# A change to a kernel

A Trainium2 kernel in raw Bass. Each change is traced through the code before it is run; then its result is given, and at the end why.

## The inputs

From the reference program:

~~~python
kernel_name = 'mk_sandwich_d4_jaxref_r4_fef1c5'
~~~

The reference program's inputs, by name, type and shape:

~~~text
L0_attn_x: float32 [8, 512, 256]
L0_attn_norm1_w: float32 [256]
L0_attn_norm2_w: float32 [256]
L0_attn_conv_w: float32 [256, 4]
L0_attn_conv_b: float32 [256]
L0_attn_wq: float32 [256, 256]
L0_attn_wk: float32 [256, 256]
L0_attn_wv: float32 [256, 256]
L0_attn_wb: float32 [256, 16]
L0_attn_wa: float32 [256, 16]
L0_attn_wo: float32 [256, 256]
L0_attn_wg: float32 [256, 691]
L0_attn_wu: float32 [256, 691]
L0_attn_wd: float32 [691, 256]
L0_ffn_router_w: float32 [256, 16]
L0_ffn_wg_r: float32 [16, 256, 64]
L0_ffn_wu_r: float32 [16, 256, 64]
L0_ffn_wd_r: float32 [16, 64, 256]
L0_ffn_wg_s: float32 [2, 256, 128]
L0_ffn_wu_s: float32 [2, 256, 128]
L0_ffn_wd_s: float32 [2, 128, 256]
L1_attn_fw_in_w: float32 [1024, 256]
L1_attn_fw_conv_w: float32 [512, 1, 4]
L1_attn_fw_conv_b: float32 [512]
L1_attn_fw_xproj_w: float32 [48, 512]
L1_attn_fw_dt_w: float32 [512, 16]
L1_attn_fw_dt_b: float32 [512]
L1_attn_fw_Alog: float32 [512, 16]
L1_attn_fw_Dp: float32 [512]
L1_attn_fw_out_w: float32 [256, 512]
L1_attn_bw_in_w: float32 [1024, 256]
L1_attn_bw_conv_w: float32 [512, 1, 4]
L1_attn_bw_conv_b: float32 [512]
L1_attn_bw_xproj_w: float32 [48, 512]
L1_attn_bw_dt_w: float32 [512, 16]
L1_attn_bw_dt_b: float32 [512]
L1_attn_bw_Alog: float32 [512, 16]
L1_attn_bw_Dp: float32 [512]
L1_attn_bw_out_w: float32 [256, 512]
L1_attn_proj_w: float32 [256, 512]
L1_attn_proj_b: float32 [256]
L1_attn_ln_w: float32 [256]
L1_attn_ln_b: float32 [256]
L1_ffn_router_w: float32 [8, 256]
L1_ffn_w1: float32 [8, 512, 256]
L1_ffn_w2: float32 [8, 256, 512]
L2_attn_W_hash: float32 [256, 16]
L2_attn_W_q: float32 [256, 256]
L2_attn_b_q: float32 [256]
L2_attn_W_v: float32 [256, 256]
L2_attn_b_v: float32 [256]
L2_attn_W_o: float32 [256, 256]
L2_attn_b_o: float32 [256]
L2_ffn_CB: float32 [256, 256]
L2_ffn_SCB: float32 [256]
L2_ffn_bias: float32 [256]
L3_attn_w_attn: float32 [256, 768]
L3_attn_w_proj: float32 [256, 256]
L3_attn_decay_raw: float32 [16]
L3_ffn_w_freq_real: float32 [256, 256]
L3_ffn_w_freq_imag: float32 [256, 256]
L3_ffn_bias: float32 [256]
~~~

## The kernel

This version passes the check below. Parts that the changes do not touch are left out, as marked.

~~~python
from contextlib import ExitStack
import numpy as np
import concourse.bass as bass
from concourse import mybir
F32 = mybir.dt.float32
BF16 = mybir.dt.bfloat16
I32 = mybir.dt.int32
U32 = mybir.dt.uint32
ALU = mybir.AluOpType
ACT = mybir.ActivationFunctionType
AX = mybir.AxisListType
P = 128
BATCH, SEQ, DIM = 8, 512, 256
TPB = SEQ // P
NT = BATCH * TPB
KC = DIM // P
# ... lines 17 to 27 left out
    def link(self, ins):
        self.mark(ins)
        self.wait()
# ... lines 31 to 52 left out
        sb = lambda name, shape, dt=F32: ctx.enter_context(nc.sbuf_tensor(name, shape, dt))
        self.X = sb("X", [P, NT, DIM])
        self.ident = sb("ident", [P, P])
# ... lines 56 to 69 left out
    chain.mark(dve.scalar_tensor_tensor(out=y, in0=t, scalar=1.5, in1=y, op0=ALU.subtract, op1=ALU.mult))
# ... lines 71 to 78 left out
def norm_stage(dve, chain, core, tiles, stage, eps=LN_EPS):
# ... lines 80 to 101 left out
        last = dve.tensor_scalar(xn[:, j, :], tiles[j], core.mv[:, j, 0:1], core.rs[:, 0, j:j + 1], ALU.subtract, ALU.mult)
# ... lines 103 to 106 left out
def back_stage(dve, chain, core, b, y, stage, y_read=None):
# ... lines 108 to 112 left out
        last = dve.tensor_scalar(core.tmp[:, j, :], y[:, j, :], core.mv[:, j, 0:1], core.rs[:, 0, j:j + 1],
                                 ALU.subtract, ALU.mult)
# ... lines 115 to 122 left out
def back(dve, chain, core, b, y, y_read=None):
# ... lines 124 to 134 left out
    core.first_loaded, core.x_loaded = (ctx.enter_context(nc.semaphore(n)) for n in ("first_loaded", "x_loaded"))
# ... lines 136 to 152 left out
def epilogue(core, out_dram, rows=range(BATCH)):
# ... lines 154 to 160 left out
def delta_project(core, qkv, gates, conv_w_dram, conv_b_dram, norm_w_dram, w_dram):
    nc = core.nc
    name = "proj"
    K = conv_w_dram.shape[1]
    HEADS, HD = 16, 16
    QK = 2 * DIM
    with ExitStack() as ctx:
        sb = lambda n, shape, dt=F32: ctx.enter_context(nc.sbuf_tensor(f"{name}_{n}", shape, dt))
        ps = lambda n, shape: ctx.enter_context(nc.psum_tensor(f"{name}_{n}", shape, F32))
        sem = Signals(nc, ctx, name)
        xn = sb("xn", [P, TPB, DIM])
        xs = sb("xs", [P, KC, K - 1 + SEQ])
        conv = sb("conv", [P, KC, SEQ])
        xc = sb("xc", [P, KC, SEQ])
        cw, cb, nw = sb("cw", [P, KC, K]), sb("cb", [P, KC]), sb("nw", [P, KC])
# ... lines 176 to 182 left out
        loaded, consts = sem("loaded"), sem("consts")
        xn_ready, turned, xs_ready, conv_ready, xc_ready = (sem(n) for n in ("xn_ready", "turned", "xs_ready", "conv_ready", "xc_ready"))
# ... lines 185 to 259 left out
        def _(dve):
# ... lines 261 to 275 left out
            def convolve(b):
                dve.wait_ge(xs_ready, b + 1)
                wait_from(dve, xc_ready, b)
                for k in range(KC):
                    chain.mark(dve.tensor_scalar(conv[:, k, :], xs[:, k, K - 1:], cw[:, k, K - 1:K], cb[:, k:k + 1], ALU.mult, ALU.add))
                chain.wait()
                for tap in range(K - 1):
                    for k in range(KC):
                        ins = dve.scalar_tensor_tensor(out=conv[:, k, :], in0=xs[:, k, tap:tap + SEQ], scalar=cw[:, k, tap:tap + 1],
                                                       in1=conv[:, k, :], op0=ALU.mult, op1=ALU.add)
                        if tap == K - 2:
                            ins.then_inc(conv_ready, 1)
                        else:
                            chain.mark(ins)
                    if tap < K - 2:
                        chain.wait()
            def lengths(b):
# ... lines 293 to 296 left out
                for c in range(2):
                    part = qkv[:, :, c * HD:(c + 1) * HD, bass.ds(HEADS * b, HEADS)]
                    scale = norm[:, 0, :].rearrange("p (j c h) -> p j c h", j=TPB, c=2)[:, :, c, :]
# ... lines 300 to 324 left out
def delta_recurrence(core, qkv, gates):
    nc = core.nc
    name = "scan"
    HEADS, HD = 16, 16
    SPANS = SEQ // P
    GROUPS = 3 * HD // 4
    G = 4
    TURNS = P // G
    HALF = HD // 2
    with ExitStack() as ctx:
        sb = lambda n, shape, dt=F32: ctx.enter_context(nc.sbuf_tensor(f"{name}_{n}", shape, dt))
        ps = lambda n, shape: ctx.enter_context(nc.psum_tensor(f"{name}_{n}", shape, F32))
# ... lines 337 to 352 left out
        def _(pe):
            for s in range(SPANS):
                for g in range(PER):
                    n = PER * s + g
                    wait_from(pe, taken, n - 3)
                    for i in range(4):
                        if g < GROUPS:
                            src = qkv[:, s, g * 4 + i, :]
                        elif i < 2:
                            src = gates[:, s, i, :]
# ... lines 363 to 373 left out
        def _(act):
            for s in range(SPANS):
                wait_from(act, states_used, TURNS * s)
                for g in range(PER):
                    n = PER * s + g
                    act.wait_ge(sent, n + 1)
                    if g < GROUPS:
                        part, at = (1, 0, 2)[g // 4], g % 4 * 4
# ... lines 382 to 417 left out
        def _(dve):
            chain = Chain(dve, chain_dve)
            chain.mark(dve.memset(states[:, 2 * G - 1, :, :], 0.0))
            def span(s):
# ... lines 422 to 428 left out
                for t in range(P):
# ... lines 430 to 453 left out
                    for i, half in enumerate(halves):
                        after(5 + i)
                        ins = dve.scalar_tensor_tensor(out=states[:, now, half, :], in0=states[:, old, half, :],
# ... lines 457 to 465 left out
def delta_finish(core, o, wo_dram, norm_w_dram, wg_dram, wu_dram, wd_dram):
# ... lines 467 to 469 left out
    HEADS, HD = 16, 16
    I = wg_dram.shape[1]
    NB = -(-I // P)
    sizes = [min(P, I - P * m) for m in range(NB)]
    with ExitStack() as ctx:
        sb = lambda n, shape, dt=F32: ctx.enter_context(nc.sbuf_tensor(f"{name}_{n}", shape, dt))
        ps = lambda n, shape: ctx.enter_context(nc.psum_tensor(f"{name}_{n}", shape, F32))
        sem = Signals(nc, ctx, name)
        xn = sb("xn", [P, TPB, DIM])
# ... lines 479 to 483 left out
        act_g, mid = sb("act_g", [P, 2, SEQ]), sb("mid", [P, 2, SEQ])
# ... lines 485 to 489 left out
        py = ps("py", [P, TPB, DIM])
        loaded = sem("loaded")
        os_ready, o_sent, oT_ready, mix_ready, hn_ready, hn_sent, hnT_ready = (
            sem(n) for n in ("os_ready", "o_sent", "oT_ready", "mix_ready", "hn_ready", "hn_sent", "hnT_ready"))
        gu_ready, silu_ready, mid_ready, y_ready, y_read, chain_dve = (
# ... lines 495 to 505 left out
        LOADS = 16 * (4 + NB)
# ... lines 507 to 516 left out
        def _(pe):
# ... lines 518 to 531 left out
            def row(b, p, first=False, last=False, more=True):
                def up(m):
# ... lines 534 to 536 left out
                    for i, w in enumerate((wg, wu)):
                        for k in range(KC):
                            done = pe.matmul(pgu[0:sizes[m], m % 2, i, :], w[:, k, m * P:m * P + sizes[m]], hnT[:, p, k, :],
                                             start=k == 0, stop=k == KC - 1)
                    done.then_inc(gu_ready, 1)
                def down(m):
# ... lines 543 to 545 left out
                    for j in range(TPB):
                        done = pe.matmul(py[:, j, :], mid[0:sizes[m], m % 2, j * P:(j + 1) * P], wd[0:sizes[m], m, :],
# ... lines 548 to 591 left out
        def _(dve):
# ... lines 593 to 600 left out
            def normalise(b, p, part):
                own = h[:, p]
# ... lines 603 to 619 left out
                else:
# ... lines 621 to 623 left out
                    for j in range(TPB):
                        ins = dve.tensor_scalar(hn[:, j, :], own[:, j, :], rs[:, 0, j:j + 1], None, ALU.mult)
# ... lines 626 to 647 left out
def delta_layer(core, conv_w, conv_b, norm1_w, norm2_w, wqkvba, wo, wg, wu, wd):
    nc = core.nc
    with ExitStack() as ctx:
        qkv = ctx.enter_context(nc.sbuf_tensor("qkv", [P, TPB, 48, P], F32))
        gates = ctx.enter_context(nc.sbuf_tensor("gates", [P, TPB, 2, P], F32))
# ... lines 653 to 655 left out
def wait_from(eng, sem, value):
    if not isinstance(value, int) or value > 0:
        eng.wait_ge(sem, value)
def fused_moe_layer(core, router_dram, wg_dram, wu_dram, wd_dram, spread_dram):
    nc = core.nc
    E = router_dram.shape[1]
    NB = wg_dram.shape[1] // P
# ... lines 663 to 665 left out
    with ExitStack() as ctx:
        sb = lambda n, shape, dt=F32: ctx.enter_context(nc.sbuf_tensor(f"{name}_{n}", shape, dt))
        ps = lambda n, shape: ctx.enter_context(nc.psum_tensor(f"{name}_{n}", shape, F32))
        sem = Signals(nc, ctx, name)
        xn = sb("xn", [P, TPB, DIM])
        xT = sb("xT", [P, 2, KC, SEQ])
# ... lines 672 to 679 left out
        at = sb("at", [P, TPB, 8], U32)
# ... lines 681 to 690 left out
        py = ps("py", [P, TPB, DIM])
        router_loaded, loaded, consts = sem("router_loaded"), sem("loaded"), sem("consts")
        xn_ready, turned, xT_ready = sem("xn_ready"), sem("turned"), sem("xT_ready")
# ... lines 694 to 696 left out
        y_ready, y_read, chain_dve = sem("y_ready"), sem("y_read"), sem("chain_dve")
# ... lines 698 to 713 left out
        def _(pe):
# ... lines 715 to 735 left out
            def row(b, p, first=False, last=False, more=True):
# ... lines 737 to 747 left out
                def down(m):
# ... lines 749 to 751 left out
                    for j in range(TPB):
                        done = pe.matmul(py[:, j, :], hT[:, m % 2, j * P:(j + 1) * P], wd[:, m, :],
# ... lines 754 to 863 left out
def row_stats(dve, chain, core, first, end, ready):
    own = slice(first, end)
# ... lines 866 to 872 left out
    chain.mark(dve.tensor_scalar(v, core.row_mv[:, own, 1], LN_EPS, None, ALU.add))
    rsqrt(dve, chain, y, v, half, t)
    dve.sem_inc(ready, 1)
def finish_stage(dve, chain, core, b, y, rows, stage):
    tiles = [y[:, j, :] for j in range(TPB)]
    wide = lambda i: rows[:, i, :].unsqueeze(1).broadcast_to([P, TPB, DIM])
    chain.wait()
    if stage == 0:
        chain.mark(dve.tensor_tensor(y, y, wide(0), ALU.add))
    elif stage % NORM_STAGES:
        norm_stage(dve, chain, core, tiles, stage % NORM_STAGES - 1)
    else:
# ... lines 885 to 887 left out
        if stage == NORM_STAGES:
            chain.link(dve.tensor_tensor(y, y, wide(1), ALU.mult))
            chain.mark(dve.tensor_tensor(y, y, wide(2), ALU.add))
        else:
            xb = core.X[:, bass.ds(TPB * b, TPB), :]
            chain.mark(dve.tensor_tensor(xb, xb, y, ALU.add))
FINISH_STAGES = 2 * NORM_STAGES + 1
def finish(dve, chain, core, b, y, rows, stages=range(FINISH_STAGES)):
    for stage in stages:
        finish_stage(dve, chain, core, b, y, rows, stage)
def mamba_direction(core, name, flipped, c_dram, part_dram, w, proj_dram, post=None):
    nc = core.nc
    CI = w["Alog"].shape[0] // P
    N = w["Alog"].shape[1]
    R = w["dt_w"].shape[0]
    K = w["conv_w"].shape[1]
    XD = w["xproj_w"].shape[1]
    Q = 2
    NQ = N // Q
    STEPS = NQ * CI
    REUSE = 4
# ... lines 909 to 919 stand in the diff
        ps = lambda n, shape: ctx.enter_context(nc.psum_tensor(f"{name}_{n}", shape, F32))
        sem = Signals(nc, ctx, name)
        in_w, xproj_w, dt_w = sb("in_w", [P, KC, 2 * CI * P]), sb("xproj_w", [P, CI, XD]), sb("dt_w", [R, CI * P])
        out_w, proj = sb("out_w", [P, CI, DIM]), sb("proj", [P, KC, DIM])
# ... lines 924 to 929 stand in the diff
        parts = sb("parts", [P, 2, SEQ], BF16)
        e = sb("e", [P, CI, SEQ])
        rest = e[:, 0, :]
        delta, du = sb("delta", [P, 2, CI, SEQ]), sb("du", [P, 2, CI, SEQ])
# ... lines 934 to 940 stand in the diff
        if post:
            rows = sb("rows", [P, 3, DIM])
        B = ps("B", [P, 2, Q, SEQ])
# ... lines 944 to 956 stand in the diff
        LOADS, LATE_LOADS = 16 * 6, 16 * (4 + (3 if post else 0))
        def time(ap):
            return ap[:, ::-1] if flipped else ap
        def chunk_read_at(s):
            return [c for c in range(CI) if (NQ * (c + 1) - 1 + Y_LAG) % STEPS == s]
        def row_of_chunk(b, c):
            return b if NQ * (c + 1) - 1 + Y_LAG < STEPS else b - 1
        @block.sync
        def _(sp):
            for dst, src in ((alog, w["Alog"]), (in_w, w["in_w"]), (cw, w["conv_w"])):
                sp.dma_start(dst[:, :, :], src.rearrange("(k p) n -> p k n", p=P)).then_inc(loaded, 16)
            with nc.allow_non_contiguous_dma(reason="short vectors"):
                for i, n in enumerate(("conv_b", "dt_b", "Dp")):
                    sp.dma_start(vec[:, i, :], w[n].rearrange("(k p) -> p k", p=P)).then_inc(loaded, 16)
            for dst, src in ((xproj_w, w["xproj_w"]), (out_w, w["out_w"]), (proj, proj_dram)):
                sp.dma_start(dst[:, :, :], src.rearrange("(k p) n -> p k n", p=P)).then_inc(late_loaded, 16)
            sp.dma_start(dt_w[:, :], w["dt_w"]).then_inc(late_loaded, 16)
            if post:
                for i, v in enumerate(post):
                    sp.dma_start(rows[:, i, :], row_of(v).broadcast_to([P, DIM])).then_inc(late_loaded, 16)
            def store_c(b):
                sp.wait_ge(xd_copied, b + 1)
                sp.dma_start(c_dram[b % 2], xd[R:R + N, :]).then_inc(c_stored, 16)
            def row(b):
                sp.wait_ge(c_stored, 16 * (b + 1))
                for s in range(STEPS):
                    q = s % NQ
                    wait_from(sp, hc_ready, STEPS * b + s - RING + 1)
                    sp.dma_start(Cs[:, s % RING, :, :], c_dram[b % 2, Q * q:Q * q + Q, :].rearrange("(a n) t -> a (n t)", a=1)
                                 .broadcast_to([P, Q * SEQ])).then_inc(c_loaded[s % RING], 16)
# ... lines 987 to 1001 left out
            if post:
                sp.wait_ge(log_ready, BATCH)
                sp.dma_start(early, part_dram[:, 0:TPB, :]).then_inc(early_fetched, 16)
            sp.wait_ge(scanned, STEPS * BATCH)
# ... lines 1006 to 1010 left out
        def _(pe):
            def spread_b(b, p, s):
                if s == 0:
                    pe.wait_ge(low_ready, b + 1)
                wait_from(pe, scanned, STEPS * b + s - 1)
                for i in range(Q):
                    last = pe.matmul(B[:, s % 2, i, :], pick[:, Q * (s % NQ) + i, :], parts[:, p, :], start=True, stop=True)
                last.then_inc(b_sent, 1)
            def add_up(b, s):
                c, q = s // NQ, s % NQ
# ... lines 1021 to 1028 stand in the diff
                wait_from(pe, z_read, CI * b)
                transposes(pe, core, xn, pw, turned)
            def inner(b, p, c):
# ... lines 1032 to 1038 stand in the diff
            def gate(b, p, c):
                bank = 1 - c % 2
                if c < 2:
                    pe.wait_ge(dt_read, CI * (b + 1))
                    wait_from(pe, proj_read, 2 * (b - 2) + c + 1)
                else:
                    pe.wait_ge(z_read, CI * b + c - 1)
                for k in range(KC):
                    last = pe.matmul(pw[:, bank, :], in_w[:, k, (CI + c) * P:(CI + c + 1) * P], xT[:, p, k, :], start=k == 0, stop=k == KC - 1)
                last.then_inc(z_ready, 1)
            def xproj(b, p, half):
                pe.wait_ge(u_ready, b + 1)
                if half == 0:
                    wait_from(pe, cat_ready, KC * (b - 2) + 1)
                for c in range(CI // 2 * half, CI // 2 * (half + 1)):
                    last = pe.matmul(pw[0:XD, 0, :], xproj_w[:, c, :], u[:, p, c, :], start=c == 0, stop=c == CI - 1)
                if half == 1:
                    last.then_inc(xd_ready, 1)
            def dt(b, c):
                if c == 0:
                    pe.wait_ge(xd_copied, b + 1)
                    wait_from(pe, cat_ready, KC * (b - 1))
                elif c == 1:
                    pe.wait_ge(xd_read, b + 1)
                else:
                    pe.wait_ge(dt_read, CI * b + c - 1)
                pe.matmul(pw[:, 1 - c % 2, :], dt_w[:, c * P:(c + 1) * P], xd[0:R, :], start=True, stop=True).then_inc(dt_ready, 1)
# ... lines 1066 to 1080 stand in the diff
                bank = 1 - half
                pe.wait_ge(cat_ready, KC * (b + 1))
                if not last:
                    pe.wait_ge(dt_read, CI * (b + 2) + 3 + half)
                for j in (2 * half, 2 * half + 1):
                    for k in range(KC):
                        done = pe.matmul(pw[:, bank, j % 2 * DIM:(j % 2 + 1) * DIM], cat[:, k, j * P:(j + 1) * P], proj[:, k, :],
                                         start=k == 0, stop=k == KC - 1)
                done.then_inc(proj_ready, 1)
            def head(b, p, s):
                if s == PE_AT["turn"]:
                    turn_input(b)
                if s in PE_AT["xi"]:
                    inner(b, p, PE_AT["xi"].index(s))
                if s in PE_AT["xd"]:
                    xproj(b, p, PE_AT["xd"].index(s))
                for c in range(CI):
                    if s == PE_AT["dt"][c]:
                        dt(b, c)
                if s in PE_AT["z"]:
                    gate(b, p, PE_AT["z"].index(s))
            def tail(b, s, last=False):
                if s in PE_AT["out"]:
                    project_out(b, PE_AT["out"].index(s), last)
                if s in PE_AT["proj"]:
                    project(b, PE_AT["proj"].index(s), last)
            def row(b, p, first=False, last=False, more=True):
                for s in range(STEPS):
                    if s + 1 < STEPS:
                        spread_b(b, p, s + 1)
                    elif not last:
# ... lines 1112 to 1114 left out
                    elif not first:
                        add_up(b - 1, s - LAG + STEPS)
                    if not last:
                        head(b + 1, 1 - p, s)
                    if not first:
                        tail(b - 1, s, last)
            for s in range(STEPS):
                if s == PE_AT["xi"][0]:
                    pe.wait_ge(loaded, LOADS)
# ... lines 1124 to 1130 stand in the diff
                add_up(BATCH - 1, s)
            for s in range(STEPS):
                tail(BATCH - 1, s, True)
        @block.scalar
        def _(act):
            chain = Chain(act, chain_act)
            act.wait_ge(loaded, LOADS)
            chain.link(act.activation(A[:, :, :], alog[:, :, :], ACT.Exp))
            chain.link(act.activation(A[:, :, :], A[:, :, :], ACT.Copy, scale=-1.0))
            act.wait_ge(consts, 2)
            chain.restart()
            def decay(b, p, s):
                c, q = s // NQ, s % NQ
                if s == 0:
                    act.wait_ge(delta_ready, b + 1)
                wait_from(act, scanned, STEPS * b + s - RING + 1)
                for i in range(Q):
                    done = act.activation(dA[:, s % RING, i, 1:], delta[:, p, c, 1:], ACT.Exp, scale=A[:, c, Q * q + i:Q * q + i + 1])
                done.then_inc(dA_ready, 1)
            def head(b, p, s):
                if s == ACT_AT["xT"]:
                    act.wait_ge(turned, b + 1)
                    wait_from(act, x_ready, b - 1)
                    for k in range(KC):
                        last = act.activation(time(xT[:, p, k, :]), pw[:, k, :], ACT.Copy)
                    last.then_inc(xT_ready, 1)
                if s in ACT_AT["tap"]:
# ... lines 1158 to 1165 stand in the diff
                if s == ACT_AT["xd"]:
                    act.wait_ge(xd_ready, b + 1)
                    wait_from(act, c_stored, 16 * b)
                    wait_from(act, low_ready, b)
                    act.activation(xd[:, :], pw[0:XD, 0, :], ACT.Copy).then_inc(xd_copied, 1)
                    act.activation(parts[0:XD, p, :], pw[0:XD, 0, :], ACT.Copy).then_inc(xd_read, 1)
                if s == ACT_AT["mid"]:
                    act.wait_ge(high_less, b + 1)
                    act.activation(parts[64:XD, p, :], rest[64:XD, :], ACT.Copy).then_inc(mid_ready, 1)
                for c in range(CI):
                    if s == ACT_AT["dt"][c]:
                        act.wait_ge(dt_ready, CI * b + c + 1)
                        wait_from(act, g_ready, STEPS * (b - 1))
                        act.activation(du[:, p, c, :], pw[:, 1 - c % 2, :], ACT.Identity, bias=vec[:, 1, c:c + 1]).then_inc(dt_read, 1)
                if s == ACT_AT["abs"]:
                    act.wait_ge(dt_read, CI * b + CI)
                    act.wait_ge(low_ready, b + 1)
                    chain.mark(act.activation(e[:, :, :], du[:, p, :, :], ACT.Abs))
                if s == ACT_AT["exp"]:
                    chain.wait()
                    chain.mark(act.activation(e[:, :, :], e[:, :, :], ACT.Exp, scale=-1.0))
                if s == ACT_AT["w"]:
                    chain.wait()
                    act.activation(delta[:, p, :, :], e[:, :, :], ACT.Identity, bias=1.0).then_inc(w_ready, 1)
                if s == ACT_AT["ln"]:
                    act.wait_ge(rest_ready, b + 1)
                    act.activation(delta[:, p, :, :], delta[:, p, :, :], ACT.Ln).then_inc(ln_ready, 1)
# ... lines 1193 to 1199 stand in the diff
                    act.activation(sz[:, p, :, :], sz[:, p, :, :], ACT.Silu).then_inc(sz_ready, 1)
            def tail(b, p, last_row=False):
                if not last_row:
                    act.wait_ge(turned, b + 3)
                wait_from(act, proj_ready, 2 * b)
                for k in range(KC):
                    last = act.activation(cat[:, k, :], time(xT[:, p, k, :]), ACT.Copy)
                last.then_inc(x_ready, 1)
            def row(b, p, first=False, last=False, more=True):
                for s in range(STEPS):
                    if s + AHEAD < STEPS:
                        decay(b, p, s + AHEAD)
                    elif not last:
                        decay(b + 1, 1 - p, s + AHEAD - STEPS)
                    if s == ACT_AT["xT"] and not first:
                        tail(b - 1, 1 - p, last)
                    if not last:
                        head(b + 1, 1 - p, s)
                chain.restart()
            for s in range(STEPS):
                head(0, 0, s)
            chain.restart()
            for s in range(AHEAD):
                decay(0, 0, s)
            rows_in_order(row)
# ... lines 1225 to 1230 stand in the diff
                wait_from(pool, proj_ready, 2 * (b - 2))
                for j in range(TPB):
                    t = TPB * b + j
                    last = pool.tensor_scalar(xn[:, j, :], core.X[:, t, :], core.row_mv[:, t, 0:1], core.row_rs[:, 0, t:t + 1],
                                              ALU.subtract, ALU.mult)
                last.then_inc(xn_ready, 1)
            def split(b, p, s):
                pool.wait_ge(xd_read, b + 1)
                wait_from(pool, log_ready, b)
                pool.wait_ge(consts, 3)
                wait_from(pool, hc_ready, STEPS * (b - 1) + s + 1)
                pool.tensor_tensor(rest[64:XD, :], xd[64:XD, :], parts[64:XD, p, :], ALU.subtract).then_inc(high_less, 1)
                pool.wait_ge(high_less, b + 1)
            def split_low(b, p, s):
                pool.wait_ge(mid_ready, b + 1)
                wait_from(pool, hc_ready, STEPS * (b - 1) + s + 1)
                pool.tensor_tensor(parts[96:XD, p, :], rest[96:XD, :], parts[96:XD, p, :], ALU.subtract).then_inc(low_ready, 1)
                pool.wait_ge(low_ready, b + 1)
            def log1p(b, p):
                pool.wait_ge(ln_ready, b + 1)
                pool.tensor_tensor(delta[:, p, :, :], delta[:, p, :, :], e[:, :, :], ALU.subtract).then_inc(log_ready, 1)
            def drive(b, p, c):
                pool.wait_ge(delta_ready, b + 1)
# ... lines 1254 to 1259 stand in the diff
                    split_low(b, p, s)
                if s == POOL_AT["log"]:
# ... lines 1262 to 1282 stand in the diff
                        normalise(b + 2)
            normalise(0)
            pool.memset(dA[:, :, :, 0:1], 0.0).then_inc(consts, 1)
            pool.memset(parts[:, :, :], 0.0).then_inc(consts, 1)
            spread = lambda at: core.ident_bf[:, at:at + N].unsqueeze(2).broadcast_to([P, N, P])
# ... lines 1288 to 1317 stand in the diff
                                             op0=ALU.subtract, op1=ALU.subtract).then_inc(rest_ready, 1)
                if s == DVE_AT["delta"]:
                    dve.wait_ge(log_ready, b + 1)
                    dve.scalar_tensor_tensor(out=delta[:, p, :, :], in0=du[:, p, :, :], scalar=0.0, in1=delta[:, p, :, :],
                                             op0=ALU.max, op1=ALU.add).then_inc(delta_ready, 1)
# ... lines 1323 to 1331 stand in the diff
                    dve.wait_ge(out_ready, KC * b + k + 1)
                    dve.wait_ge(x_ready, b + 1)
                    dve.tensor_tensor(time(cat[:, k, :]), pw[:, k, :], time(cat[:, k, :]), ALU.add).then_inc(cat_ready, 1)
                if s in DVE_AT["end"]:
                    half = DVE_AT["end"].index(s)
                    dve.wait_ge(proj_ready, 2 * b + half + 1)
                    pp = pw[:, 1 - half, :].rearrange("p (j n) -> p j n", n=DIM)
                    own = y[:, 2 * half:2 * half + 2, :]
                    if not post:
                        wait_from(dve, stored, 16 * b)
                        dve.tensor_copy(own, pp).then_inc(proj_read, 1)
                    else:
                        dve.wait_ge(fetched, 16 * b + 16)
                        dve.tensor_tensor(own, pp, own, ALU.add).then_inc(proj_read, 1)
            def drive(b, p, s):
                c, q = s // NQ, s % NQ
                if q == 0:
                    dve.wait_ge(du_ready, CI * b + c + 1)
                dve.wait_ge(b_sent, STEPS * b + s + 1)
                dve.tensor_tensor(B[:, s % 2, :, :], B[:, s % 2, :, :], du[:, p, c, :].unsqueeze(1).broadcast_to([P, Q, SEQ]),
                                  ALU.mult).then_inc(g_ready, 1)
            def scan(b, s):
                dve.wait_ge(dA_ready, STEPS * b + s + 1)
                wait_from(dve, summed, STEPS * b + s - REUSE + 1)
                dve.wait_ge(g_ready, STEPS * b + s + 1)
                flat = lambda t: t.rearrange("p n t -> p (n t)")
                dve.tensor_tensor_scan(flat(G[:, s % REUSE, :, :]), flat(dA[:, s % RING, :, :]), flat(B[:, s % 2, :, :]), 0.0, ALU.mult, ALU.add
                                       ).then_inc(scanned, 1)
            def row(b, p, first=False, last=False, more=True):
                for s in range(STEPS):
                    drive(b, p, s)
                    for c in chunk_read_at(s):
                        of = row_of_chunk(1, c)
                        if of == 1:
# ... lines 1366 to 1395 left out
    row(0, 0, first=True)
# ... lines 1397 to 1410 left out
def expert_mlp_layer(core, router_dram, w1_dram, w2_dram, part_dram, post):
# ... lines 1412 to 1417 left out
    with ExitStack() as ctx:
        sb = lambda n, shape, dt=F32: ctx.enter_context(nc.sbuf_tensor(f"{name}_{n}", shape, dt))
        ps = lambda n, shape: ctx.enter_context(nc.psum_tensor(f"{name}_{n}", shape, F32))
        sem = Signals(nc, ctx, name)
        xn = sb("xn", [P, TPB, DIM])
        xT = sb("xT", [P, 2, KC, SEQ])
# ... lines 1424 to 1428 left out
        at = sb("at", [P, TPB, 8], U32)
# ... lines 1430 to 1440 left out
        py = ps("py", [P, 2, TPB, DIM])
        loaded, consts = sem("loaded"), sem("consts")
        w_loaded = [sem(f"w_loaded{e}") for e in range(2)]
        xn_ready, turned, xT_ready = sem("xn_ready"), sem("turned"), sem("xT_ready")
        logits_ready, gap_ready, exps_ready = sem("logits_ready"), sem("gap_ready"), sem("exps_ready")
        up_ready, h_ready, y_ready, y_read, chain_dve = sem("up_ready"), sem("h_ready"), sem("y_ready"), sem("y_read"), sem("chain_dve")
# ... lines 1447 to 1467 left out
        def _(pe):
# ... lines 1469 to 1480 left out
            def row(b, p, first=False, last=False, more=True):
                def up(e):
                    for c in range(HC):
                        n = UP * b + HC * e + c
                        wait_from(pe, h_ready, n - 1)
                        for k in range(KC):
                            done = pe.matmul(ph[:, c % 2, :], w1[:, e, k, c * P:(c + 1) * P], xT[:, p, k, :],
                                             start=k == 0, stop=k == KC - 1)
                        done.then_inc(up_ready, 1)
                def down(e):
                    pe.wait_ge(h_ready, UP * b + HC * (e + 1))
                    wait_from(pe, y_read, E * b + e - 1)
                    for j in range(TPB):
                        for c in range(HC):
                            done = pe.matmul(py[:, e % 2, j, :], hT[:, e % 2, c, j * P:(j + 1) * P], w2[:, e, c, :],
# ... lines 1496 to 1536 left out
        def _(dve):
# ... lines 1538 to 1564 left out
            def row(b, p, first=False, last=False, more=True):
                for e in range(E):
                    dve.wait_ge(y_ready, E * b + e + 1)
                    for j in range(TPB):
                        g = gate[:, p, j, e:e + 1]
                        if e == 0:
                            ins = dve.tensor_scalar(acc[:, j, :], py[:, 0, j, :], g, None, ALU.mult)
                        else:
                            ins = dve.scalar_tensor_tensor(out=acc[:, j, :], in0=py[:, e % 2, j, :], scalar=g, in1=acc[:, j, :],
# ... lines 1574 to 1597 left out
def bucket_attention_layer(core, hash_dram, wq_dram, bq_dram, wv_dram, bv_dram, wo_dram, bo_dram, limits_dram, pick_dram):
    nc = core.nc
    name = "lsh"
    HEADS, HD = 8, 32
    SPAN = P // HEADS
# ... lines 1603 to 1605 left out
    QUADS, GROUPS = 4, 2
    BLOCKS, RING, COUNTS = UNITS // QUADS, 3, 8
# ... lines 1608 to 1621 left out
    def rounds_of(first=False, last=False, more=True, tail=False):
        gone = ("y",) * first + ("q", "v") * (last or tail) + ("x", "hash", "angle") * (tail or not more)
        done = (("sum", 1), ("spread", 1)) * first + (("sum", 0), ("spread", 0)) * tail
# ... lines 1625 to 1632 left out
    def rounds_in(slot, b, p, first, last, more, tail):
# ... lines 1634 to 1640 left out
        own = (-1, 1 - p) if part else (0, p)
# ... lines 1642 to 1653 left out
    with ExitStack() as ctx:
        sb = lambda n, shape, dt=F32: ctx.enter_context(nc.sbuf_tensor(f"{name}_{n}", shape, dt))
        ps = lambda n, shape: ctx.enter_context(nc.psum_tensor(f"{name}_{n}", shape, F32))
# ... lines 1657 to 1660 left out
        xn, xT = sb("xn", [P, TPB, DIM]), sb("xT", [P, 2, KC, SEQ])
        q = sb("q", [P, KC, SEQ])
        rest = sb("rest", [P, SEQ])
        parts = sb("parts", [P, 3, KC, SEQ], BF16)
# ... lines 1665 to 1671 left out
        before = sb("before", [P, COUNTS, SEQ], BF16)
# ... lines 1673 to 1694 left out
        parts_dram = nc.dram_tensor("lsh_query_parts", (3, HEADS, HD, SEQ), BF16, kind="Internal").ap()
        LOADS = 16 * 9
# ... lines 1697 to 1700 left out
        def _(sp):
# ... lines 1702 to 1715 left out
            def stacked(b, half):
                done = s.late_loaded if half else s.early_loaded
# ... lines 1718 to 1746 left out
        def _(pool):
# ... lines 1748 to 1754 left out
            def tie(b, block):
                at = block % 2 * QUADS
# ... lines 1757 to 1784 left out
        def _(pe):
            def long_step(kind, part, p, step):
                if kind == "q":
                    return pe.matmul(spare[:, :], wq[:, step, part * P:(part + 1) * P], xT[:, p, step, :], start=step == 0, stop=step == 1)
                at = (2 * part + step) * P
# ... lines 1790 to 1830 left out
            def count(b, block):
# ... lines 1832 to 1836 left out
                for h, j, at in heads:
                    own = slice(h // 2 * 2 * SPAN, (h // 2 + 1) * 2 * SPAN)
                    pe.matmul(ranks[own, :], mine[:, h, own], before[:, at, :], start=block == 0, stop=False, skip_group_check=True)
                for h, j, at in heads:
                    own = slice(h // 2 * 2 * SPAN, (h // 2 + 1) * 2 * SPAN)
# ... lines 1842 to 1844 left out
            def scores(b, p, n):
# ... lines 1846 to 1853 left out
                own = slice(i * P, (i + 1) * P)
# ... lines 1855 to 1857 left out
            def turn(b, n):
# ... lines 1859 to 1876 left out
            def row(b, p, first=False, last=False, more=True, tail=False):
                for n in range(UNITS if not tail else SLOTS_IN_TAIL):
# ... lines 1879 to 1881 left out
                    if (n >= 3 or not first) and not (tail and n >= 3):
                        at, _, item = old(3)
# ... lines 1884 to 1887 left out
                    if (n >= 8 or not first) and not (tail and n >= 8):
                        ob, op, at = old(8)
# ... lines 1890 to 2038 left out
def decay_attention_layer(core, wqk_dram, wv_dram, wo_dram, decay_dram, log_dist_dram, pick_dram):
    nc = core.nc
    name = "causal"
    HEADS, HD, ROOM = 16, 16, 32
    GROUPS, QUADS = 2, P // ROOM
    PER_GROUP = HEADS // GROUPS
    SIDES = ((0, 0, 1, 1, 0, 2, 1, 2), (0, 1, 0, 1, 2, 0, 2, 1))
    QKC = 2 * DIM // P
    BIG, LARGEST = 1e30, 3e38
    UNITS = HEADS * TPB
    BLOCKS = UNITS // QUADS
    RING = 3
# ... lines 2051 to 2055 left out
    with ExitStack() as ctx:
        sb = lambda n, shape, dt=F32: ctx.enter_context(nc.sbuf_tensor(f"{name}_{n}", shape, dt))
        ps = lambda n, shape: ctx.enter_context(nc.psum_tensor(f"{name}_{n}", shape, F32))
# ... lines 2059 to 2063 left out
        after = sb("after", [P, P])
        xn, xT = sb("xn", [P, TPB, DIM]), sb("xT", [P, KC, SEQ])
        rest = sb("rest", [P, 2, SEQ])
        parts = sb("parts", [P, 3, QKC, SEQ], BF16)
# ... lines 2068 to 2084 left out
        parts_dram = nc.dram_tensor("qk_parts", (3, 2 * HEADS, HD, SEQ), BF16, kind="Internal").ap()
        LOADS = 16 * 6
# ... lines 2087 to 2385 left out
def linear_layer(core, name, w_dram, scale_dram, bias_dram, dft=None, out_dram=None):
    nc = core.nc
    with ExitStack() as ctx:
        sb = lambda n, shape, dt=F32: ctx.enter_context(nc.sbuf_tensor(f"{name}_{n}", shape, dt))
        sem = Signals(nc, ctx, name)
        xn = sb("xn", [P, TPB, DIM])
        xT = sb("xT", [P, KC, SEQ])
        w = sb("w", [P, KC, DIM])
        bias = sb("bias", [P, DIM])
        scale = sb("scale", [P, DIM])
# ... lines 2396 to 2400 left out
        pt = ctx.enter_context(nc.psum_tensor(f"{name}_pt", [P, KC, SEQ], F32))
        py = ctx.enter_context(nc.psum_tensor(f"{name}_py", [P, TPB, DIM], F32))
        loaded, w_ready, w_acc = sem("loaded"), sem("w_ready"), sem("w_acc")
        xn_ready, turned, xT_ready, y_ready, y_read = (sem(n) for n in ("xn_ready", "turned", "xT_ready", "y_ready", "y_read"))
# ... lines 2405 to 2501 left out
        core = Core(nc, ctx)
# ... lines 2503 to 2534 left out
    turn = 2 * np.pi * (np.outer(n, n) % DIM) / DIM
# ... lines 2536 to 2585 left out
~~~

## The check

Each version is built for the chip and then run in the instruction-level simulator with its race detector on. The run must end, and the outputs must be finite and agree with the reference within bounds. A version can fail by a data race, a semaphore race, a deadlock, NaN or inf, wrong values, a read of memory that it has not written, or a refusal by the build. The simulator fills memory that was never written with NaN and refuses most reads of bytes that still belong to an earlier tile.

## Change 1, to the kernel above

~~~diff
--- before.py
+++ after.py
@@ -909,11 +909,11 @@
     RING = 4
     AHEAD = 2
     LAG = 2
-    PE_AT = {'turn': 0, 'xi': (1, 2, 4, 5), 'out': (6, 7, 8, 9), 'xd': (10, 11), 'dt': (13, 13, 15, 15), 'proj': (17, 18), 'z': (21, 22, 24, 25)}
-    ACT_AT = {'xT': 1, 'tap': (2, 3, 5, 6), 'silu': 8, 'xd': 12, 'mid': 14, 'dt': (14, 14, 16, 16), 'abs': 17, 'exp': 18, 'w': 19, 'ln': 21,
-              'z': (22, 23, 25, 26), 'silu_z': 28}
-    DVE_AT = {'conv': (3, 4, 6, 7), 'cat': (9, 11), 'end': (19, 20), 'rest': 20, 'delta': 23}
-    POOL_AT = {'parts': 13, 'low': 15, 'xn': 20, 'log': 21, 'du': (24, 25, 26, 27)}
+    PE_AT = {'turn': 0, 'xi': (1, 2, 5, 7), 'out': (7, 8, 10, 11), 'xd': (16, 16), 'dt': (18, 18, 19, 19), 'proj': (21, 22), 'z': (24, 25, 27, 28)}
+    ACT_AT = {'xT': 1, 'tap': (2, 4, 6, 9), 'silu': 15, 'xd': 17, 'mid': 19, 'dt': (19, 19, 20, 20), 'abs': 21, 'exp': 21, 'w': 22, 'ln': 24,
+              'z': (25, 26, 28, 29), 'silu_z': 30}
+    DVE_AT = {'cat': (10, 13), 'end': (23, 24), 'rest': 23, 'delta': 26}
+    POOL_AT = {'conv': 3, 'parts': 18, 'low': 20, 'xn': 23, 'log': 25, 'du': (27, 28, 29, 30)}
     Y_LAG = LAG + 1
     with ExitStack() as ctx:
         sb = lambda n, shape, dt=F32: ctx.enter_context(nc.sbuf_tensor(f"{name}_{n}", shape, dt))
@@ -924,6 +924,7 @@
         cw, vec = sb("cw", [P, CI, K]), sb("vec", [P, 3, CI])
         alog, A = sb("alog", [P, CI, N]), sb("A", [P, CI, N])
         pick = sb("pick", [P, N, P], BF16)
+        skip = sb("skip", [P, CI, P])
         xn, xT = sb("xn", [P, TPB, DIM]), sb("xT", [P, 2, KC, SEQ])
         u, sz = sb("u", [P, 2, CI, SEQ]), sb("sz", [P, 2, CI, SEQ])
         xd = sb("xd", [XD, SEQ])
@@ -934,7 +935,6 @@
         Cs = sb("Cs", [P, RING, Q, SEQ])
         dA = sb("dA", [P, RING, Q, SEQ])
         G = sb("G", [P, REUSE, Q, SEQ])
-        yz = sb("yz", [P, CI, SEQ])
         cat = xn.rearrange("p (k j) n -> p k (j n)", k=KC)
         y = core.tmp
         early = e[:, 0:2, :].rearrange("p a (j n) -> p (a j) n", n=DIM)
@@ -944,13 +944,13 @@
         py = ps("py", [P, 2, SEQ])
         pw = ps("pw", [P, 2, SEQ])
         loaded, late_loaded, consts = sem("loaded"), sem("late_loaded"), sem("consts")
-        names = ("pick_half xn_ready turned xT_ready x_ready xi_ready tap_ready conv_ready u_ready z_ready z_read sz_ready xd_ready xd_copied xd_read "
+        names = ("pick_half conv_part xn_ready turned xT_ready x_ready xi_ready tap_ready conv_ready u_ready z_ready z_read sz_ready xd_ready xd_copied xd_read "
                  "dt_ready dt_read w_ready rest_ready ln_ready log_ready delta_ready du_ready c_stored high_less mid_ready low_ready "
-                 "b_sent dA_ready g_ready scanned hc_ready summed y_ready yz_ready "
+                 "b_sent dA_ready g_ready scanned hc_ready summed y_ready "
                  "out_ready cat_ready proj_ready proj_read stored fetched early_fetched stats_ready chain_dve chain_act").split()
-        (pick_half, xn_ready, turned, xT_ready, x_ready, xi_ready, tap_ready, conv_ready, u_ready, z_ready, z_read, sz_ready, xd_ready, xd_copied, xd_read,
+        (pick_half, conv_part, xn_ready, turned, xT_ready, x_ready, xi_ready, tap_ready, conv_ready, u_ready, z_ready, z_read, sz_ready, xd_ready, xd_copied, xd_read,
          dt_ready, dt_read, w_ready, rest_ready, ln_ready, log_ready, delta_ready, du_ready, c_stored, high_less, mid_ready, low_ready,
-         b_sent, dA_ready, g_ready, scanned, hc_ready, summed, y_ready, yz_ready,
+         b_sent, dA_ready, g_ready, scanned, hc_ready, summed, y_ready,
          out_ready, cat_ready, proj_ready, proj_read, stored, fetched, early_fetched, stats_ready, chain_dve, chain_act) = (sem(n) for n in names)
         c_loaded = [sem(f"c_loaded{i}") for i in range(RING)]
         block = sem.block()
@@ -1021,8 +1021,9 @@
                 pe.wait_ge(hc_ready, STEPS * b + s + 1)
                 if q == 0:
                     wait_from(pe, y_ready, CI * b + c - 1)
+                    pe.matmul(py[:, c % 2, :], skip[:, c, :], u[:, b % 2, c, :], start=True, stop=False)
                 for i in range(Q):
-                    done = pe.matmul(py[:, c % 2, :], core.ident[:, :], G[:, s % REUSE, i, :], start=q == 0 and i == 0, stop=q == NQ - 1 and i == Q - 1)
+                    done = pe.matmul(py[:, c % 2, :], core.ident[:, :], G[:, s % REUSE, i, :], start=False, stop=q == NQ - 1 and i == Q - 1)
                 done.then_inc(summed, 1)
             def turn_input(b):
                 pe.wait_ge(xn_ready, b + 1)
@@ -1032,7 +1033,7 @@
                 if c < 2:
                     pe.wait_ge(xT_ready, b + 1)
                 else:
-                    pe.wait_ge(conv_ready, CI * b + c - 1)
+                    pe.wait_ge(tap_ready, CI * b + c - 1)
                 for k in range(KC):
                     last = pe.matmul(pw[:, c % 2, :], in_w[:, k, c * P:(c + 1) * P], xT[:, p, k, :], start=k == 0, stop=k == KC - 1)
                 last.then_inc(xi_ready, 1)
@@ -1066,15 +1067,15 @@
             def project_out(b, at, last):
                 m, half = at // 2, at % 2
                 if at == 0:
-                    pe.wait_ge(yz_ready, CI * (b + 1))
+                    pe.wait_ge(y_ready, CI * (b + 1))
                 if half == 0:
                     if not last:
-                        pe.wait_ge(conv_ready, CI * (b + 2) + 3 + m)
+                        pe.wait_ge(tap_ready, CI * (b + 2) + 3 + m)
                     else:
                         pe.wait_ge(z_read, CI * BATCH)
                         wait_from(pe, proj_read, 2 * b)
                 for c in range(CI // 2 * half, CI // 2 * (half + 1)):
-                    done = pe.matmul(pw[:, m, :], out_w[:, c, m * P:(m + 1) * P], yz[:, c, :], start=c == 0, stop=c == CI - 1)
+                    done = pe.matmul(pw[:, m, :], out_w[:, c, m * P:(m + 1) * P], sz[:, b % 2, c, :], start=c == 0, stop=c == CI - 1)
                 if half == 1:
                     done.then_inc(out_ready, 1)
             def project(b, half, last):
@@ -1124,7 +1125,7 @@
                 if s == PE_AT["xd"][0]:
                     pe.wait_ge(late_loaded, LATE_LOADS)
                 head(0, 0, s)
-            pe.wait_ge(consts, 3)
+            pe.wait_ge(consts, 3 + CI)
             spread_b(0, 0, 0)
             rows_in_order(row)
             for s in range(STEPS - LAG, STEPS):
@@ -1158,8 +1159,13 @@
                     c = ACT_AT["tap"].index(s)
                     act.wait_ge(xi_ready, CI * b + c + 1)
                     wait_from(act, y_ready, CI * (b - 1))
-                    act.activation(u[:, p, c, :], pw[:, c % 2, :], ACT.Identity, bias=vec[:, 0, c:c + 1], scale=cw[:, c, K - 1:K]
-                                   ).then_inc(tap_ready, 1)
+                    taps = (e[:, :, :], delta[:, p, :, :])[c % 2]
+                    wait_from(act, log_ready, b)
+                    wait_from(act, conv_ready, CI * b + c - 1)
+                    act.activation(u[:, p, c, :], pw[:, c % 2, :], ACT.Identity, bias=vec[:, 0, c:c + 1], scale=cw[:, c, K - 1:K])
+                    for back_by in range(1, K):
+                        last = act.activation(taps[:, back_by - 1, :], pw[:, c % 2, :], ACT.Copy, scale=cw[:, c, K - 1 - back_by:K - back_by])
+                    last.then_inc(tap_ready, 1)
                 if s == ACT_AT["silu"]:
                     act.wait_ge(conv_ready, CI * b + CI)
                     act.activation(u[:, p, :, :], u[:, p, :, :], ACT.Silu).then_inc(u_ready, 1)
@@ -1193,7 +1199,7 @@
                 if s in ACT_AT["z"]:
                     c = ACT_AT["z"].index(s)
                     act.wait_ge(z_ready, CI * b + c + 1)
-                    wait_from(act, yz_ready, CI * (b - 1))
+                    wait_from(act, out_ready, KC * (b - 1))
                     act.activation(sz[:, p, c, :], pw[:, 1 - c % 2, :], ACT.Copy).then_inc(z_read, 1)
                 if s == ACT_AT["silu_z"]:
                     act.wait_ge(z_read, CI * b + CI)
@@ -1225,6 +1231,16 @@
             tail(BATCH - 1, (BATCH - 1) % 2, True)
         @block.gpsimd
         def _(pool):
+            def convolve(b, p, at):
+                c, back_by = at // (K - 1), at % (K - 1) + 1
+                taps = (e[:, :, :], delta[:, p, :, :])[c % 2]
+                own = u[:, p, c, back_by:]
+                if back_by == 1:
+                    pool.wait_ge(tap_ready, CI * b + c + 1)
+                else:
+                    pool.wait_ge(conv_part, (K - 2) * (CI * b + c) + back_by - 1)
+                pool.tensor_tensor(own, own, taps[:, back_by - 1, 0:SEQ - back_by], ALU.add
+                                   ).then_inc(conv_ready if back_by == K - 1 else conv_part, 1)
             def normalise(b):
                 pool.wait_ge(stats_ready, 1 if b == 0 else 2)
                 wait_from(pool, turned, b)
@@ -1254,6 +1270,8 @@
                 pool.wait_ge(u_ready, b + 1)
                 pool.tensor_tensor(du[:, p, c, :], delta[:, p, c, :], u[:, p, c, :], ALU.mult).then_inc(du_ready, 1)
             def head(b, p, s):
+                if 0 <= s - POOL_AT["conv"] < CI * (K - 1):
+                    convolve(b, p, s - POOL_AT["conv"])
                 if s == POOL_AT["parts"]:
                     split(b, p, s)
                 if s == POOL_AT["low"]:
@@ -1262,21 +1280,11 @@
                     log1p(b, p)
                 if s in POOL_AT["du"]:
                     drive(b, p, POOL_AT["du"].index(s))
-            def gated(b, p, c):
-                pool.wait_ge(sz_ready, b + 1)
-                pool.wait_ge(y_ready, CI * b + c + 1)
-                pool.tensor_tensor(yz[:, c, :], yz[:, c, :], sz[:, p, c, :], ALU.mult).then_inc(yz_ready, 1)
             def row(b, p, first=False, last=False, more=True):
                 for s in range(STEPS):
                     pool.wait_ge(scanned, STEPS * b + s + 1)
                     pool.wait_ge(c_loaded[s % RING], 16 * (STEPS // RING) * b + 16 * (s // RING + 1))
                     pool.tensor_tensor(G[:, s % REUSE, :, :], G[:, s % REUSE, :, :], Cs[:, s % RING, :, :], ALU.mult).then_inc(hc_ready, 1)
-                    for c in chunk_read_at(s):
-                        of = row_of_chunk(1, c)
-                        if of == 1:
-                            gated(b, p, c)
-                        elif not first:
-                            gated(b - 1, 1 - p, c)
                     if not last:
                         head(b + 1, 1 - p, s)
                     if s == POOL_AT["xn"] and more:
@@ -1288,30 +1296,17 @@
             pool.tensor_tensor(pick[:, :, :], spread(32), spread(64), ALU.add).then_inc(pick_half, 1)
             pool.wait_ge(pick_half, 1)
             pool.tensor_tensor(pick[:, :, :], pick[:, :, :], spread(96), ALU.add).then_inc(consts, 1)
+            pool.wait_ge(loaded, LOADS)
+            for c in range(CI):
+                pool.tensor_tensor(skip[:, c, :], core.ident[:, :], vec[:, 2, c:c + 1].broadcast_to([P, P]), ALU.mult).then_inc(consts, 1)
             for s in range(STEPS):
                 head(0, 0, s)
             normalise(1)
             rows_in_order(row)
-            for c in range(CI):
-                if row_of_chunk(BATCH, c) < BATCH:
-                    gated(BATCH - 1, (BATCH - 1) % 2, c)
         @block.vector
         def _(dve):
             chain = Chain(dve, chain_dve)
-            def convolve(b, p, c):
-                dve.wait_ge(tap_ready, CI * b + c + 1)
-                src, dst = pw[:, c % 2, :], u[:, p, c, :]
-                for back_by in range(1, K):
-                    ins = dve.scalar_tensor_tensor(out=dst[:, back_by:], in0=src[:, 0:SEQ - back_by],
-                                                   scalar=cw[:, c, K - 1 - back_by:K - back_by], in1=dst[:, back_by:],
-                                                   op0=ALU.mult, op1=ALU.add)
-                    if back_by < K - 1:
-                        chain.link(ins)
-                    else:
-                        ins.then_inc(conv_ready, 1)
             def head(b, p, s):
-                if s in DVE_AT["conv"]:
-                    convolve(b, p, DVE_AT["conv"].index(s))
                 if s == DVE_AT["rest"]:
                     dve.wait_ge(w_ready, b + 1)
                     dve.scalar_tensor_tensor(out=e[:, :, :], in0=delta[:, p, :, :], scalar=1.0, in1=e[:, :, :],
@@ -1323,9 +1318,8 @@
             def read_sum(b, p, c):
                 dve.wait_ge(summed, STEPS * b + NQ * (c + 1))
                 if c == 0:
-                    wait_from(dve, out_ready, KC * b)
-                dve.scalar_tensor_tensor(out=yz[:, c, :], in0=u[:, p, c, :], scalar=vec[:, 2, c:c + 1], in1=py[:, c % 2, :],
-                                         op0=ALU.mult, op1=ALU.add).then_inc(y_ready, 1)
+                    dve.wait_ge(sz_ready, b + 1)
+                dve.tensor_tensor(sz[:, p, c, :], py[:, c % 2, :], sz[:, p, c, :], ALU.mult).then_inc(y_ready, 1)
             def tail(b, s):
                 if s in DVE_AT["cat"]:
                     k = DVE_AT["cat"].index(s)
~~~

### Trace

1. The diff, hunk by hunk.
 - Schedule tables: every `PE_AT`, `ACT_AT`, `DVE_AT` and `POOL_AT` position moves. `xd` goes from (10, 11) to (16, 16), `dt` becomes (18, 18, 19, 19), and `conv` moves from the Vector to the Pool table.
 - SBUF: `skip` [P, CI, P] is added and `yz` [P, CI, SEQ] is removed.
 - Semaphores: `conv_part` is added and `yz_ready` is removed.
 - PE `add_up`: a `skip` x `u` matmul opens each `py` group, and all the G matmuls use start=False.
 - PE `inner`: the `pw` bank guard becomes `tap_ready`.
 - PE `project_out`: it waits on `y_ready` and `tap_ready` and reads `sz`.
 - PE: the `consts` wait becomes 3 + CI.
 - ACT tap: K activations now write `u` and a tap buffer inside `e` or `delta`.
 - ACT z: the guard becomes `out_ready`.
 - Pool: gains `convolve` and the `skip` build, and loses `gated`.
 - DVE: loses `convolve`. `read_sum` becomes one multiply into `sz`.

2. Sizes. The tuples have four entries, so CI = 4. With `POOL_AT['conv']` at 3 and K = 4, the Pool convolves at s = 3..14, and ACT's silu sits at 15. `taps[:, back_by - 1, :]` uses indices 0..2 of a dimension of 4, in bounds. SBUF per partition gains 4*128*4 = 2048 bytes and loses 4*512*4 = 8192, so space shrinks.

3. Are the tap buffers ordered? For c = 0, b = 0, ACT writes `u[:, 0, 0, :]` and then e[0..2]; the last write raises `tap_ready` to 1. The Pool waits `tap_ready >= 1` for back_by = 1. It then waits `conv_part >= 1` and `>= 2`, and its last add raises `conv_ready` to 1. For c = 1 the waits are `conv_part >= 3` and `>= 4`, matching two increments per chunk. Before c = 2 overwrites `e`, ACT waits `conv_ready >= 4*b + 1`, which is chunk 0 finished. For c = 3 it waits for chunk 1. The Pool's own read-after-write stays within each core's partitions and is waited on besides.

4. Can the tap writes hit live data of another row? For `e`, the last reader of row b-1 is `log1p`, covered by `wait_from(act, log_ready, b)`. For `delta[:, p]`, the previous tenant is row b-2. Its `drive` reads precede `du_ready`, then `g_ready`, `scanned`, `summed` and `y_ready`, and ACT waits `y_ready >= CI*(b-1)`. The decay reads are on ACT itself and precede `dA_ready`, for which the DVE's scan waits before it raises `scanned`, so the same `y_ready` wait covers them. Nothing is open there.

5. `pw` banks in the early part. `inner` c = 2 at s = 5 rewrites bank 0 after `tap_ready >= 4b+1`, and every ACT read of chunk 0 precedes that increment. `project_out` m = 0 waits `tap_ready >= 4(b+2)+3`, which covers chunk 2 of the head row; m = 1 asks for 4 and covers chunk 3. The DVE no longer reads `pw` for taps, so no second reader needs a wait.

6. The doubled entries of the tables need a look at how each is consumed. For `dt` the code is `for c in range(CI): if s == PE_AT["dt"][c]: dt(b, c)`, so a repeated 18 calls c = 0 and c = 1. ACT consumes its `dt` the same way. The entry `xd` is consumed otherwise:
 `if s in PE_AT["xd"]: xproj(b, p, PE_AT["xd"].index(s))`.
 Does (16, 16) still yield both halves? At s = 16, `in` is true once, and `(16, 16).index(16)` returns 0. At s = 17 the test is false. Only `xproj(b, p, 0)` is ever issued. The old (10, 11) gave indices 0 and 1. The `head` function is printed in full and no hunk touches it.

7. Consequence by hand for b = 0. In the preamble loop, PE reaches `head(0, 0, 16)`. It waits `u_ready >= 1`, which ACT's silu supplies after `conv_ready >= 4`. It issues the matmuls for c in range(0, 2) into `pw[0:XD, 0, :]`: c = 0 with start, c = 1 without stop. The increment is under `if half == 1: last.then_inc(xd_ready, 1)`, so `xd_ready` stays 0.
 At s = 17 ACT runs `act.wait_ge(xd_ready, b + 1)`, a wait for 1. The only printed increment is the one in `xproj`, never reached. ACT stops.
 At s = 18 PE calls `dt(0, 0)` with `pe.wait_ge(xd_copied, 1)`; `xd_copied` comes from ACT's next activation, so PE stops.
 The Pool stops in `split` at s = 18 on `xd_read >= 1`. The DVE stops at s = 23 on `w_ready >= 1`. The sync queue stops at its first `xd_copied` or `c_stored` wait. No engine can free another.

8. Does something fail earlier in the preamble? The `skip` build reads `vec` after `pool.wait_ge(loaded, LOADS)` with LOADS = 96, the six transfers on `loaded`. Its operands are SBUF on both sides, legal for GpSimd. The Pool increments `consts` 3 + 4 = 7 times, equal to PE's wait; ACT's wait for 2 is met by the two memsets, first in Pool order. `sz_ready` and `y_ready` belong to the rows and are never reached. The unstopped accumulation group in bank 0 is read by nobody, since ACT is blocked before the read.

9. Remaining places. `read_sum` takes one PSUM and one SBUF tensor, which the Trainium skill's PSUM page allows (at most one tensor input from PSUM). It waits `sz_ready >= b+1` before overwriting `sz`. In `add_up`, the `skip` matmul with start=True clears the bits of the whole bank and writes all 512 columns, so the later start=False matmuls accumulate. It follows `y_ready >= CI*b + c - 1`, which frees that bank. The z write of `sz[:, p]` waits `out_ready >= KC*(b-1)`, so row b-2 has been projected. These are coherent but come after the stall.

10. Weighing. The rewiring of convolution, skip term and gate closes where printed. The repeated 16 in `PE_AT['xd']` drops the second half of the x projection together with its only `xd_ready` increment. That is certain on every schedule and is met in the first row's preamble. The forecast is a hang, with ACT waiting on `xd_ready`, ahead of any wrong value.

Verdict before the run: it deadlocks (chance of passing: 3 in 100).

### Result

The version deadlocked.

~~~text
DeadlockException: Deadlock detected!
simulate(): machine quiescent with 49 timeline(s) still parked — deadlock:
  core 0 I-11339: parked on SemWait { wait: SyncWait { sync_type: semaphore, id: 175, ant_name: Some("fw_xd_copied"), wait_mode: sem_ge_imm, wait_value: Some(1), wait_reg: None }, receive_overhead_ns: 0 }
  core 0 I-11917: parked on SemWait { wait: SyncWait { sync_type: semaphore, id: 175, ant_name: Some("fw_xd_copied"), wait_mode: sem_ge_imm, wait_value: Some(1), wait_reg: None }, receive_overhead_ns: 29 }
  core 0 I-14102: parked on SemWait { wait: SyncWait { sync_type: semaphore, id: 174, ant_name: Some("fw_xd_ready"), wait_mode: sem_ge_imm, wait_value: Some(1), wait_reg: None }, receive_overhead_ns: 8 }
[cut]
~~~

## Trying a fix

Step 6 found this fault and step 7 its stall: the parked wait for `fw_xd_ready` at 1 is ACT's, and a `fw_xd_copied` wait at 1 fits PE's `dt(0, 0)`. The message is cut. Both halves must be issued at step 16, so `head` should test each entry.

~~~diff
--- before.py
+++ after.py
@@ -1094,6 +1094,7 @@
                 if s in PE_AT["xi"]:
                     inner(b, p, PE_AT["xi"].index(s))
-                if s in PE_AT["xd"]:
-                    xproj(b, p, PE_AT["xd"].index(s))
+                for half in range(2):
+                    if s == PE_AT["xd"][half]:
+                        xproj(b, p, half)
                 for c in range(CI):
                     if s == PE_AT["dt"][c]:
~~~

Half 0 and half 1 now run back to back in bank 0, so the group stops and `xd_ready` rises once per row. No other table consumed through `index` repeats an entry. The bank guards hold when recounted. The remaining risk is a fault hidden behind the stall, in the rows that never ran: the `sz` gate, the `skip` group with `b % 2`, or left-out row code. Chance of passing: 85 in 100.

The patched version passed the check.

The patch cures the fault: both halves are issued and the rows then run to correct outputs in the simulator; the patched version was not run on a chip. It gives up nothing of the change and keeps `(16, 16)`. "Both halves must be issued at step 16" is too strong: `xd_ready` is raised by half 1, and PE first depends on ACT's answer at 18, so half 1 could also run at 17. `xi`, `z`, `out` and `proj` still use `.index`.

## Why change 1 failed

The rule comes from the code: a tuple read through `in` and `.index` needs distinct entries, while one read by `if s == PE_AT["dt"][c]` does not. Before the change the entries 10 and 11 were distinct, so each half had its own slot.

A chip would hang too: the increment is absent from the program, and the Trainium skill's page on debugging hangs lists an unsatisfiable semaphore wait as a usual cause.

The trace in hindsight. The forecast of a hang was right, and steps 6 and 7 decided it.

Step 1 says that every position in the four tables moves, which is false: `'turn': 0`, `'xT': 1`, the first two entries of `'xi'` and the first of `'tap'` stay. Nothing later rests on it.

Step 8 has a slip: "`sz_ready` and `y_ready` belong to the rows and are never reached". `silu_z` sits in ACT's `head`, which the preamble runs at s = 30, so the `sz_ready` increment belongs to the preamble as well. It is unreached only because ACT is parked at s = 17.

Step 7's claim that the DVE stops at s = 23 rests on its left-out preamble. Steps 2 and 3 take K = 4, which is not printed. The patched version keeps the convolution, skip and gate rewiring, so its pass supports steps 3 to 5 and 9 in the simulator only.

To carry over. When schedule positions are merged onto one slot, check how each tuple is consumed: under `if s in T` with `T.index(s)`, a repeated entry drops the later item and any semaphore increment it carries.
